# A change to a kernel

A Trainium2 kernel in raw Bass for eight cores. Each change is traced through the code before it is run; then its result is given, and at the end why.

## The inputs

From the reference program:

~~~python
kernel_name = 'mk_prb_d1_jaxref_1024_5dbbf7'
~~~

The reference program's inputs, by name, type and shape, before any split over the cores:

~~~text
L0_attn_x: float32 [32, 2048, 1024]
L0_attn_w_in: float32 [3072, 1024]
L0_attn_w_out: float32 [1024, 1024]
L0_ffn_weight_q: int8 [1024, 1024]
L0_ffn_weight_scale: float32 [1024]
L0_ffn_bias: float32 [1024]
~~~

## The kernel

This version passes the check below. Parts that the changes do not touch are left out, as marked.

~~~python
import numpy as np
import ml_dtypes
import concourse.bass as bass
import concourse.mybir as mybir
from concourse.bass_utils import run_bass_kernel_spmd
from contextlib import ExitStack
F32 = mybir.dt.float32
BF16 = mybir.dt.bfloat16
I8 = mybir.dt.int8
U32 = mybir.dt.uint32
ALU = mybir.AluOpType
AF = mybir.ActivationFunctionType
AX = mybir.AxisListType.X
BF = ml_dtypes.bfloat16
H = 16
E = 1024
TOK = 512
NCORES = 8
SEQ = 2048
SLOPES = [2.0 ** (-(h + 1) * 8.0 / H) for h in range(H)]
MAGIC = 12582912.0
SCALE = 0.125
NE = 7
CENTER = 32.0
NPB = 5
PAIR2 = 3
NXR = 3
ENGS = ("sync", "tensor", "vector", "scalar", "gpsimd")
SEM_OF = {"tensor": "T", "vector": "V", "scalar": "S", "gpsimd": "G"}
TILES = [4, 0, 1, 2, 3]
STEPS = 5
SLOTS = 8
PV_BEAT = {0: 4, 1: 4, 2: 5, 3: 5, 4: 6}
PV_BEAT_ODD = {0: 4, 1: 4, 2: 5, 3: 5, 4: 5}
PER_BLOCK = STEPS * SLOTS
PLAN = [
# ... lines 37 to 46 left out
    [("V", 0, 1), ("V", 0, 2), ("V", 0, 3), None, None],
    [None, ("K", 2, 0), ("Q", 2, 0), ("V", 1, 0), None],
    [None, ("K", 3, 0), ("Q", 3, 0), ("V", 1, 1), None],
    [("V", 1, 2), ("K", 4, 0), ("Q", 4, 0), ("V", 1, 3), None],
    [None, ("K", 5, 0), ("Q", 5, 0), None, None],
    [None, ("K", 6, 0), None, ("Q", 6, 0), None],
    [None, ("K", 7, 0), ("Q", 7, 0), None, None],
    PLAN[7],
]
XN_LOAD = {(0, 0): 0, (1, 0): 1, (2, 0): 2, (3, 0): 3}
XN_STAT = {(1, 1): 0, (2, 1): 1, (3, 1): 2, (4, 1): 3}
XN_NORM = {(1, 2): 0, (2, 2): 1, (3, 2): 2, (4, 2): 3}
XN_AMAX = {(1, 4): 0, (2, 4): 1, (3, 4): 2, (4, 4): 3}
XN_TURN_DMA = (5, 4)
XN_SCALES = (5, 0)
XR_LOAD_OWN = {(5, 0): 0, (7, 0): 1, (7, 3): 2}
XQ_MAKE_OWN = {(7, 1): 0}
XQ_TURN_OWN = {(7, 3): 0}
XR_LOAD = {(3, 3): 3}
XQ_MAKE = {(0, 2): 1, (1, 3): 2, (4, 2): 3}
XB_MAKE = {(0, 1): 0, (2, 3): 1, (4, 3): 2, (5, 2): 3}
XQ_TURN = {(0, 4): 1, (3, 2): 2, (4, 4): 3}
FROWS_AT = (2, 0)
LAST_SLOT = [("FO", 0, 0), ("FO", 0, 1), ("FO", 1, 0), ("FO", 1, 1), ("FO", 2, 0)]
END_PLAN = {(0, 0): ("F", 2, 1), (0, 2): ("F", 3, 0), (0, 3): ("F", 3, 1), (0, 4): ("P", 0, 0),
            (1, 0): ("P", 0, 1), (1, 1): ("P", 1, 0), (1, 2): ("P", 1, 1), (1, 3): ("P", 2, 0),
            (1, 4): ("P", 2, 1), (2, 0): ("P", 3, 0), (2, 1): ("P", 3, 1)}
LAST_LOAD = {(0, 1): 0, (0, 2): 1, (5, 0): 2, (6, 3): 3}
LAST_MAKE = {(4, 4): 0, (5, 3): 1, (6, 4): 2, (7, 2): 3}
LAST_TURN = {(5, 2): 0, (6, 3): 1, (7, 2): 2, (7, 4): 3}
LAST_BIAS = {(5, 2): 0, (6, 1): 1, (7, 1): 2}
END_BIAS = (0, 0)
FIRST_NORM = {(1, 0): 0, (1, 1): 1, (1, 2): 2, (1, 3): 3}
FIRST_TURN = {(1, 4): 0, (2, 0): 1, (2, 1): 2, (2, 2): 3}
FIRST_WEIGHTS = {(2, 4): (8, 9, 10, 11, 12, 13, 14, 15)}
FIRST_MEAN = {(2, 0): 0, (2, 1): 1, (2, 2): 2, (2, 3): 3}
FIRST_AMAX = {(0, 1): 0, (0, 2): 1, (0, 3): 2, (0, 4): 3}
FIRST_SCALES = (1, 0)
SECOND_LOAD = {(0, 3): 0, (0, 4): 1, (1, 0): 2, (1, 1): 3}
SECOND_STAT = {(1, 4): 0, (2, 1): 1, (2, 4): 2, (3, 2): 3}
SECOND_NORM = {(2, 0): 0, (2, 2): 1, (3, 0): 2, (3, 3): 3}
SECOND_AMAX = {(2, 2): 0, (2, 4): 1, (3, 2): 2, (3, 4): 3}
SECOND_TURN = (4, 1)
STORE_STEP = 2
def _split3(x):
    out = []
    rest = np.asarray(x, np.float64)
    for _ in range(3):
        part = rest.astype(np.float32).astype(BF)
        out.append(part)
        rest = rest - part.astype(np.float64)
    return out
def _host_constants():
    c = {}
    c["ident"] = np.eye(128, dtype=BF)
    jj = np.arange(128)[None, :]
    pp = np.arange(128)[:, None]
    tri = np.zeros((128, 256), BF)
    tri[:, 0:128] = np.where(jj > pp, 0.0, 1.0).astype(BF)
# ... lines 106 to 109 left out
    for h in range(2 * PAIR2):
        s8 = 8.0 * SLOPES[h]
        keys = _split3(-s8 * (pos + CENTER + 256.0))
        for slot in range(2):
            sign = 1.0 if slot == 0 else -1.0
            off = _split3(np.full(512, sign * s8 * 256.0))
            rows = [np.full(512, s8).astype(BF)] + keys + off
            for r in range(NE):
                er[h % 2, r, slot, h // 2] = rows[r]
    c["erows"] = er.reshape(2, NE, 2 * PAIR2 * 512)
    kb = np.zeros((128, H - 2 * PAIR2, 8), np.float32)
# ... lines 121 to 127 left out
    for v, (qrow, sign) in enumerate([(np.zeros(512, BF), 1.0), (q, -1.0), (q, 1.0)]):
        rows = [qrow] + [one] * 3 + [(one * BF(sign)).astype(BF)] * 3
        for r in range(NE):
            fr[v, r, :] = rows[r][None, :]
    c["frows"] = fr.reshape(3, NE, 1024)
    return c
class Prog:
    def __init__(self, sem_names):
        self.ops = {e: [] for e in ENGS}
        self.cnt = {s: 0 for s in sem_names}
    def op(self, eng, fn, waits=(), inc=True):
        sem = SEM_OF[eng] if inc else None
        self.ops[eng].append((fn, list(waits), sem, 1))
        if sem is None:
            return None
        self.cnt[sem] += 1
        return (sem, self.cnt[sem])
    def dma(self, eng, dst, src, sem, waits=()):
        self.ops[eng].append((lambda e, d=dst, s=src: e.dma_start(out=d, in_=s), list(waits), sem, 16))
        self.cnt[sem] += 16
        return (sem, self.cnt[sem])
    def turn(self, dst, src, sem, waits=()):
        self.ops["sync"].append((lambda e, d=dst, s=src: e.dma_start_transpose(d, s), list(waits), sem, 16))
        self.cnt[sem] += 16
        return (sem, self.cnt[sem])
    def emit(self, block, sems):
        for eng_name in ENGS:
            ops_list = self.ops[eng_name]
            deco = {"sync": block.sync, "tensor": block.tensor, "vector": block.vector,
                    "scalar": block.scalar, "gpsimd": block.gpsimd}[eng_name]
            def body(eng, ops_list=ops_list):
                seen = {}
                for fn, waits, sem, amt in ops_list:
                    for (s, v) in waits:
                        if v > seen.get(s, 0):
                            eng.wait_ge(sems[s], v)
                            seen[s] = v
                    inst = fn(eng)
                    if sem is not None:
                        inst.then_inc(sems[sem], amt)
            deco(body)
def build_nc(n_seq=4, n_blk=4):
    nc = bass.Bass("TRN2", target_bir_lowering=False)
    NT = n_seq * n_blk
    def dram(name, shape, dt, kind="ExternalInput"):
        return nc.dram_tensor(name, shape, dt, kind=kind).ap()
    xh = dram("x", [NT * TOK, E], F32)
    outh = dram("out", [NT * TOK, E], F32, "ExternalOutput")
    w2h = dram("w2", [16, 128, 1024], F32)
    wvh = dram("wv", [2, 128, 4096], F32)
# ... lines 178 to 187 left out
    with ExitStack() as ctx:
        def sb(name, shape, dt):
            return ctx.enter_context(nc.sbuf_tensor(name, shape, dt))
        wv_sb = sb("wv_sb", [128, 2 * 8 * 512], BF16)
        wout_sb = sb("wout_sb", [128, 8 * 1024], BF16)
        wq_sb = sb("wq_sb", [128, 8 * 1024], BF16)
# ... lines 194 to 197 left out
        tri_sb = sb("tri_sb", [128, 256], BF16)
        xpre = [sb(f"xpre{i}", [128, 1024], F32) for i in range(2)]
        xn = [sb(f"xn{i}", [128, 1024], BF16) for i in range(4)]
        xres = [sb(f"xres{i}", [128, 1024], F32) for i in range(3)]
        xqt = sb("xqt", [128, 512], F32)
        xq = sb("xq", [128, 1024], BF16)
        xqfm = [sb(f"xqfm{i}", [128, 1024], BF16) for i in range(2)]
        xnfm = [sb(f"xnfm{i}", [128, 8 * 512], BF16) for i in range(2)]
        qa = sb("qa", [128, 4 * 512], BF16)
        qb = sb("qb", [128, 4 * 512], BF16)
# ... lines 208 to 214 left out
        ofm = [sb(f"ofm{i}", [128, 8 * 512], BF16) for i in range(2)]
        rbuf = sb("r", [128, 512], F32)
        ubuf = [sb(f"u{i}", [128, 512], F32) for i in range(4)]
        small = sb("small", [128, 126], F32)
        small_at = 0
        def cut(n, w):
            nonlocal small_at
            o = small_at
            small_at += n * w
            return [small[:, o + i * w:o + (i + 1) * w] for i in range(n)]
        stbn = cut(4, 12)
        mv = cut(4, 2)
        veps = cut(4, 1)
        negm = cut(3, 4)
        rstd = cut(3, 4)
        amx = cut(2, 4)
        xs = cut(3, 4)
        rxs = cut(1, 4)[0]
        alpha = cut(3, 4)
        mhalf = cut(1, 1)[0]
        nmr = cut(1, 4)[0]
        def ps(name, cols):
            return ctx.enter_context(nc.psum_tensor(name, [128, cols], F32))
        sc = [ps(f"sc{i}", 1024) for i in range(2)]
        oa = ps("oa", 512)
        ob = ps("ob", 512)
        dn = [ps(f"dn{i}", 512) for i in range(2)]
        dma_sems = (["TN", "TQ0", "TQ1", "C", "CK", "CI", "CW", "CB", "XS2", "XS3", "WV0", "WV1", "WO", "WQ", "EA", "EB", "FA", "FB"]
                    + [f"W{i}" for i in range(4)] + [f"WB{i}" for i in range(16)] + [f"WG{i}" for i in range(4)] + [f"WS{i}" for i in range(4)]
                    + [f"XP{i}" for i in range(2)] + [f"XR{i}" for i in range(NXR)]
                    + [f"ST{i}" for i in range(8)])
        sem_names = ["T", "V", "S", "G"] + dma_sems
        sems = {s: ctx.enter_context(nc.semaphore(s)) for s in sem_names}
        P = Prog(sem_names)
        def kslot(h, slot, c0, w):
            t = ka if h % 2 == 0 else kb
            o = (slot * PAIR2 + h // 2) * 512 + c0
            return t[:, o:o + w]
        def k2slot(p, slot):
            o = (slot * (8 - PAIR2) + p - PAIR2) * 512
            return k2[:, o:o + 512]
        def q2tile(p):
            return q2[:, 512 * (p % 2):512 * (p % 2) + 512]
        def qtile(h, buf, c0, w):
            t = qa if h % 2 == 0 else qb
            return t[:, buf * 512 + c0:buf * 512 + c0 + w]
        def vlhs(h, slot, tc):
            o = ((slot * 4 + tc) * 8 + h // 2) * 192
            return vst[:, o:o + 128] if h % 2 == 0 else vst[:, o + 64:o + 192]
        def vdst(slot, tc, half):
            o = ((slot * 4 + tc) * 8 + half * 4) * 192
            v = vst[:, o:o + 768].rearrange("p (a h d) -> p a h d", a=4, h=3)
            return v[:, :, 0:3:2, :]
        def rows_of(t, tc):
            r = t * TOK + tc * 128
            return slice(r, r + 128)
        dn_free = [[], []]
        dn_next = 0
        sc_free = [[], []]
        o_free = []
        p_free = [[] for _ in range(NPB)]
        r_free = []
        u_free = [[] for _ in range(8)]
        wqk_free = [[] for _ in range(4)]
        wb_free = [[], []]
        wqk_ready = {}
        w2bf_done = {}
        k_done = {}
        q_done = {}
        v_done = {}
        k_seen = {}
        q_seen = {}
        v_seen = {}
        f_ready = {}
        ofm_done = {}
        ofm_free = [[], []]
        xnfm_ready = {}
        xnfm_free = [[], []]
        xpre_ready = {}
        xpre_free = [[], []]
        xn_ready = {}
        xn_free = [[] for _ in range(4)]
        xres_ready = {}
        xres_free = [[] for _ in range(NXR)]
        xb_ready = {}
        xq_ready = {}
        xq_free = []
        xqt_free = []
        xqfm_ready = {}
        xqfm_free = [[], []]
        stats = {}
        u_ready = {}
        sc_done = {}
# ... lines 308 to 312 left out
        after = []
        last_adds = []
        def xsrc(t, tc):
            if tc < 2 or t > 1:
                return xpre[tc % 2]
            return xres[tc - 2 + t]
        ci_tok = P.dma("sync", ident_sb[:, :], identh, "CI")
        for tc in range(4):
            xpre_ready[(0, tc)] = P.dma("sync", xsrc(0, tc)[:, :], xh[rows_of(0, tc), :],
                                        f"XP{tc}" if tc < 2 else f"XS{tc}")
        z = []
        for t_, r0, r1 in [(ka, 64, 128), (kb, 0, 64)]:
            z.append(P.op("scalar", lambda e, a=t_, r0=r0, r1=r1: e.memzero(a[r0:r1, :])))
        for t_, r0, r1 in [(qa, 64, 128), (qb, 0, 64)]:
            z.append(P.op("scalar", lambda e, a=t_, r0=r0, r1=r1: e.memzero(a[r0:r1, :])))
        e_tok = [P.dma("sync", ka[64:64 + NE, :], erowh[0], "EA", waits=[z[0]]),
                 P.dma("sync", kb[0:NE, :], erowh[1], "EB", waits=[z[1]])]
        def load_frows(buf, variant, waits):
            a = P.dma("sync", qa[64:64 + NE, buf * 512:buf * 512 + 1024], frowh[variant], "FA", waits=waits)
            b = P.dma("sync", qb[0:NE, buf * 512:buf * 512 + 1024], frowh[variant], "FB")
            return [a, b]
        f_odd = load_frows(2, 2, [z[2], z[3]])
        f_even = load_frows(0, 0, f_odd)
        for buf in range(2):
            f_ready[buf] = f_even
            f_ready[2 + buf] = f_odd
        c_tok = P.dma("sync", tri_sb[:, :], trih, "C")
        kb_tok = P.dma("sync", kbias_sb[:, :], kbiash, "CK")
        late_c = {}
        def load_late_constants():
            late_c["wsb"] = P.dma("sync", wsb_sb[:, :], wsbh, "CW")
            late_c["biasb"] = P.dma("sync", biasb_sb[:, :], biasbh, "CB")
        QK = [(k, p) for p in range(8) for k in ("K", "Q")]
        def fc_of(seq):
            kind, p = QK[seq % 16]
            return 8 + p if kind == "K" else p
        def wtile(seq):
            if seq < 16:
                t_ = wq_sb if seq < 8 else wout_sb
                return t_[:, 1024 * (seq % 8):1024 * (seq % 8) + 1024]
            return wqk[seq % 4][:, :]
        def load_first(seq, waits=()):
            wqk_ready[seq] = P.dma("gpsimd", wtile(seq), w2h[fc_of(seq)], f"WB{seq}", waits=waits)
        def load_wqk(seq):
            if not 16 <= seq < 16 * NT:
                return
            i = seq % 4
            if seq < 32:
                waits = wqk_free[i] + ([w2bf_done[seq - 4]] if seq >= 20 else [])
                wqk_ready[seq] = P.dma("gpsimd", wqk[i][:, :], w2h[fc_of(seq)], f"WG{i}", waits=waits)
            else:
                waits = list(wqk_free[i])
                if seq < 48:
                    waits += [w2bf_done[seq - 16], w2bf_done[28 + i]]
                wqk_ready[seq] = P.dma("sync", wqk[i][:, :], w2bf[fc_of(seq)], f"W{i}", waits=waits)
        def store_wqk(seq):
            if 16 <= seq < 32:
                w2bf_done[seq] = P.dma("sync", w2bf[fc_of(seq)], wqk[seq % 4][:, :], f"WS{seq % 4}",
                                       waits=[wqk_ready[seq]])
# ... lines 372 to 377 left out
        def load_wv0():
            wv_tok.append(P.dma("gpsimd", wv_sb[:, 0:4096], wvh[0], "WV0"))
        def set_ones():
            vones = vst[:, :].rearrange("p (a c) -> p a c", c=192)[:, :, 64:128]
            ones_tok.append(P.op("gpsimd", lambda e: e.memset(vones, 1.0)))
        def load_wv1():
            wv_tok.append(P.dma("gpsimd", wv_sb[:, 4096:8192], wvh[1], "WV1"))
        def load_wq():
            late_w["wq"] = P.dma("gpsimd", wq_sb[:, :], wqh, "WQ", waits=wb_free[0] + xnfm_ready[1])
        def load_wout():
            late_w["wout"] = P.dma("gpsimd", wout_sb[:, :], wouth, "WO", waits=wb_free[1] + xnfm_ready[1])
        def xn_load(t, tc):
            if (t, tc) not in xpre_ready:
                i = tc % 2
                if t == 1 and tc >= 2:
                    sem, free = f"XR{tc - 1}", xres_free[tc - 1]
                else:
                    sem, free = f"XP{i}", xpre_free[i]
                xpre_ready[(t, tc)] = P.dma("sync", xsrc(t, tc)[:, :], xh[rows_of(t, tc), :], sem, waits=free)
        def xn_stat(t, tc):
            i, g = tc % 4, t % 3
            x = xsrc(t, tc)
            P.op("vector", lambda e: e.bn_stats(out=stbn[i][:, 0:6], in_=x[:, 0:512]),
                 waits=[xpre_ready[(t, tc)]], inc=False)
            v = P.op("vector", lambda e: e.bn_stats(out=stbn[i][:, 6:12], in_=x[:, 512:1024]))
            v = P.op("vector", lambda e: e.bn_aggr(out=mv[i][:, :], in_=stbn[i][:, :]), waits=[v])
            n = P.op("gpsimd", lambda e: e.tensor_scalar(
                out=negm[g][:, tc:tc + 1], in0=mv[i][:, 0:1], scalar1=-1.0, scalar2=0.0,
                op0=ALU.mult, op1=ALU.add), waits=[v])
            d = P.op("gpsimd", lambda e: e.tensor_scalar(
                out=x[:, :], in0=x[:, :], scalar1=negm[g][:, tc:tc + 1], scalar2=1.0,
                op0=ALU.add, op1=ALU.mult), waits=[n])
            stats[("d", t, tc)] = d
            ve = P.op("gpsimd", lambda e: e.tensor_scalar(
                out=veps[i][:, :], in0=mv[i][:, 1:2], scalar1=1e-5, scalar2=1.0,
                op0=ALU.add, op1=ALU.mult))
            stats[("rstd", t, tc)] = P.op("gpsimd", lambda e: e.tensor_tensor(
                out=rstd[g][:, tc:tc + 1], in0=veps[i][:, :], in1=mhalf[:, :], op=ALU.pow),
                waits=[ve, g_half])
        def xn_first(tc):
            x = xsrc(0, tc)
            P.op("vector", lambda e: e.bn_stats(out=stbn[tc][:, 0:6], in_=x[:, 0:512]),
                 waits=[xpre_ready[(0, tc)]], inc=False)
            v = P.op("vector", lambda e: e.bn_stats(out=stbn[tc][:, 6:12], in_=x[:, 512:1024]))
            v = P.op("vector", lambda e: e.bn_aggr(out=mv[tc][:, :], in_=stbn[tc][:, :]), waits=[v])
            ve = P.op("gpsimd", lambda e: e.tensor_scalar(
                out=veps[tc][:, :], in0=mv[tc][:, 1:2], scalar1=1e-5, scalar2=1.0,
                op0=ALU.add, op1=ALU.mult), waits=[v])
            n = P.op("gpsimd", lambda e: e.tensor_scalar(
                out=negm[0][:, tc:tc + 1], in0=mv[tc][:, 0:1], scalar1=-1.0, scalar2=0.0,
                op0=ALU.mult, op1=ALU.add))
            r = P.op("gpsimd", lambda e: e.tensor_tensor(
                out=rstd[0][:, tc:tc + 1], in0=veps[tc][:, :], in1=mhalf[:, :], op=ALU.pow),
                waits=[ve, g_half])
            m = P.op("gpsimd", lambda e: e.tensor_tensor(
                out=nmr[:, tc:tc + 1], in0=negm[0][:, tc:tc + 1], in1=rstd[0][:, tc:tc + 1], op=ALU.mult),
                waits=[n, r])
            stats[("n", tc)] = n
            stats[("rstd", 0, tc)] = r
            xn_ready[(0, tc)] = P.op("scalar", lambda e: e.activation(
                out=xn[tc][:, :], in_=x[:, :], func=AF.Identity, bias=nmr[:, tc:tc + 1],
                scale=rstd[0][:, tc:tc + 1]), waits=[m])
        def xn_less_mean(tc):
            x = xsrc(0, tc)
            stats[("d", 0, tc)] = P.op("gpsimd", lambda e: e.tensor_scalar(
                out=x[:, :], in0=x[:, :], scalar1=negm[0][:, tc:tc + 1], scalar2=1.0,
                op0=ALU.add, op1=ALU.mult), waits=[stats[("n", tc)], xn_ready[(0, tc)]])
        def xn_norm(t, tc):
            i, g = tc % 4, t % 3
            x = xsrc(t, tc)
            tok = P.op("gpsimd", lambda e: e.tensor_scalar(
                out=xn[tc][:, :], in0=x[:, :], scalar1=rstd[g][:, tc:tc + 1], scalar2=1.0,
                op0=ALU.mult, op1=ALU.mult),
                waits=[stats[("rstd", t, tc)], stats[("d", t, tc)]] + xn_free[tc])
            xn_ready[(t, tc)] = tok
        def xn_amax(t, tc):
            i, g = tc % 4, t % 3
            x = xsrc(t, tc)
            tok = P.op("vector", lambda e: e.tensor_reduce(
                out=amx[t % 2][:, tc:tc + 1], in_=x[:, :], axis=AX, op=ALU.max,
                apply_absolute_value=True), waits=[stats[("d", t, tc)]])
            if t <= 1 and tc >= 2:
                xres_free[tc - 2 + t][:] = [tok, xn_ready[(t, tc)]]
            else:
                xpre_free[tc % 2][:] = [tok, xn_ready[(t, tc)]]
            stats[("amx", t, tc)] = tok
        def xn_scales(t):
            g = t % 3
            v = P.op("vector", lambda e: e.tensor_tensor(
                out=rxs[:, :], in0=amx[t % 2][:, :], in1=rstd[g][:, :], op=ALU.mult),
                waits=[stats[("rstd", t, 3)], stats[("amx", t, 3)]])
            v = P.op("vector", lambda e: e.tensor_scalar(
                out=xs[g][:, :], in0=rxs[:, :], scalar1=1e-6, scalar2=1.0 / 127.0,
                op0=ALU.max, op1=ALU.mult), waits=[v])
            v = P.op("vector", lambda e: e.reciprocal(out=rxs[:, :], in_=xs[g][:, :]), waits=[v])
            v = P.op("vector", lambda e: e.tensor_tensor(
                out=alpha[g][:, :], in0=rxs[:, :], in1=rstd[g][:, :], op=ALU.mult), waits=[v])
            stats[("alpha", t)] = v
        def turn(src, ready):
            nonlocal dn_next
            b = dn_next % 2
            dn_next += 1
            bank = dn[b][:, :].bitcast(BF16)
            tok = None
            for ec in range(8):
                tok = P.op("tensor", lambda e, ec=ec: e.transpose(
                    bank[:, 128 * ec:128 * (ec + 1)], src[:, 128 * ec:128 * (ec + 1)], ident_sb[:, :]),
                    waits=(ready + [ci_tok] + dn_free[b]) if ec == 0 else (), inc=(ec == 7))
            return b, bank, tok
        def xn_turn_dma(t):
            for tc in range(4):
                dst = xnfm[t % 2][:, :].rearrange("p (a b) -> p a b", b=512)[:, :, 128 * tc:128 * (tc + 1)]
                tok = P.turn(dst, xn[tc][:, :], "TN", [xn_ready[(t, tc)]] + xnfm_free[t % 2])
            for tc in range(4):
                xn_free[tc] = [tok]
            xnfm_ready[t] = [tok]
        def xn_turn(t, tc):
            b, bank, tok = turn(xn[tc], [xn_ready[(t, tc)]])
            xn_free[tc] = [tok]
            def evac():
                dst = xnfm[t % 2][:, :].rearrange("p (a b) -> p a b", b=512)[:, :, 128 * tc:128 * (tc + 1)]
                src = bank.rearrange("p (a b) -> p a b", a=8)
                if tc == 3:
                    s = P.op("scalar", lambda e: e.copy(out=dst, in_=src), waits=[tok])
                else:
                    s = P.op("vector", lambda e: e.tensor_copy(out=dst, in_=src), waits=[tok])
                dn_free[b] = [s]
                xnfm_ready.setdefault(t, []).append(s)
            after.append(evac)
        def xres_of(t, tc):
            if t == NT - 1 and tc < 2:
                return xpre[tc], xpre_free[tc], f"XP{tc}"
            i = (4 * t + (tc - 2 if t == NT - 1 else tc)) % NXR
            return xres[i], xres_free[i], f"XR{i}"
        def xr_load(t, tc):
            buf, free, sem = xres_of(t, tc)
            xres_ready[(t, tc)] = P.dma("sync", buf[:, :], xh[rows_of(t, tc), :], sem, waits=free)
        def xq_make(t, tc):
            buf, g = xres_of(t, tc)[0], t % 3
            for hf in range(2):
                cols = slice(512 * hf, 512 * hf + 512)
                a = P.op("gpsimd", lambda e, cols=cols: e.tensor_scalar(
                    out=xqt[:, :], in0=buf[:, cols], scalar1=negm[g][:, tc:tc + 1],
                    scalar2=alpha[g][:, tc:tc + 1], op0=ALU.add, op1=ALU.mult),
                    waits=[xres_ready[(t, tc)], stats[("alpha", t)]] + xqt_free)
                v = P.op("gpsimd", lambda e: e.tensor_scalar(
                    out=xqt[:, :], in0=xqt[:, :], scalar1=1.0, scalar2=MAGIC,
                    op0=ALU.mult, op1=ALU.add), waits=[a])
                v = P.op("gpsimd", lambda e, cols=cols: e.tensor_scalar(
                    out=xq[:, cols], in0=xqt[:, :], scalar1=1.0, scalar2=-MAGIC,
                    op0=ALU.mult, op1=ALU.add), waits=[v] + xq_free)
                xqt_free[:] = [v]
            xq_ready[(t, tc)] = v
            stats[("taken", t, tc)] = a
        def xq_bias(t, tc):
            buf = xres_of(t, tc)[0]
            for q in range(4):
                cols = slice(256 * q, 256 * q + 256)
                xb_ready[(t, tc)] = P.op("gpsimd", lambda e, cols=cols: e.tensor_tensor(
                    out=buf[:, cols], in0=buf[:, cols], in1=biasb_sb[:, cols], op=ALU.add),
                    waits=[late_c["biasb"], stats[("taken", t, tc)]])
        def xq_turn(t, tc):
            dst = xqfm[tc % 2][:, :].rearrange("p (a b) -> p a b", a=8)
            tok = P.turn(dst, xq[:, :], f"TQ{tc % 2}", [xq_ready[(t, tc)]] + xqfm_free[tc % 2])
            xq_free[:] = [tok]
            xqfm_ready[(t, tc)] = tok
        def group(n, lhs, rhs, waits):
            nonlocal dn_next
            b = dn_next % 2
            dn_next += 1
            tok = None
            for k in range(n):
                tok = P.op("tensor", lambda e, k=k: e.matmul(
                    out=dn[b][:, :], lhsT=lhs(k), rhs=rhs(k), start=(k == 0), stop=(k == n - 1)),
                    waits=(waits + dn_free[b]) if k == 0 else (), inc=(k == n - 1))
            return b, tok
        def group_kq(kind, t, p):
            seq = 16 * t + QK.index((kind, p))
            w = wtile(seq)
            b, tok = group(8, lambda k: w[:, 128 * k:128 * (k + 1)],
                           lambda k: xnfm[t % 2][:, 512 * k:512 * (k + 1)],
                           [wqk_ready[seq]] + xnfm_ready[t])
            if seq >= 16:
                wqk_free[seq % 4] = [tok]
            else:
                wb_free[seq // 8] = [tok]
            xnfm_free[t % 2] = [tok]
            if seq + 4 >= 32:
                load_wqk(seq + 4)
            def evac():
                if 20 <= seq + 4 < 32:
                    load_wqk(seq + 4)
                if p >= PAIR2:
                    if kind == "K":
                        dst, old = k2slot(p, t % 2), k_seen.get((t % 2, p), [])
                    else:
                        dst, old = q2tile(p), q_seen.get(("q2", p % 2), [])
                    v = P.op("vector", lambda e: e.tensor_copy(out=dst, in_=dn[b][:, :]), waits=[tok] + old)
                    dn_free[b] = [v]
                    (k_done if kind == "K" else q_done)[(t, p)] = [v]
                    return
                if kind == "K":
                    o = ((t % 2) * PAIR2 + p) * 512
                    da, db = ka[0:64, o:o + 512], kb[64:128, o:o + 512]
                    old = k_seen.get((t % 2, p), [])
                else:
                    buf = 2 * (t % 2) + p % 2
                    da, db = qa[0:64, buf * 512:buf * 512 + 512], qb[64:128, buf * 512:buf * 512 + 512]
                    old = q_seen.get(buf, [])
                s = P.op("scalar", lambda e: e.copy(out=da, in_=dn[b][0:64, :]), waits=[tok] + old)
                v = P.op("vector", lambda e: e.tensor_copy(out=db, in_=dn[b][64:128, :]), waits=[tok] + old)
                dn_free[b] = [s, v]
                (k_done if kind == "K" else q_done)[(t, p)] = [s, v]
            after.append(evac)
        def group_v(t, half, tc):
            b, tok = group(8, lambda k: xnfm[t % 2][:, 512 * k + 128 * tc:512 * k + 128 * (tc + 1)],
                           lambda k: wv_sb[:, 4096 * half + 512 * k:4096 * half + 512 * (k + 1)],
                           [wv_tok[half]] + xnfm_ready[t])
            xnfm_free[t % 2] = [tok]
            def evac():
                old = v_seen.get((t % 2, half), [])
                s2 = P.op("scalar", lambda e: e.copy(
                    out=vdst(t % 2, tc, half), in_=dn[b][:, :].rearrange("p (a h d) -> p a h d", a=4, h=2)),
                    waits=[tok] + old)
                dn_free[b] = [s2]
                v_done[(t, half)] = s2
            after.append(evac)
        def u_of(t, tc, half):
            i = 2 * tc + half
            if t == NT - 1 and tc >= 2:
                return i, xn[i - 4][:, :].bitcast(F32)
            return i % 4, ubuf[i % 4][:, :]
        def group_f(t, tc, half):
            b, tok = group(8, lambda k: xqfm[tc % 2][:, 128 * k:128 * (k + 1)],
                           lambda k: wq_sb[:, 1024 * k + 512 * half:1024 * k + 512 * (half + 1)],
                           [xqfm_ready[(t, tc)], late_w["wq"]])
            xqfm_free[tc % 2] = [tok]
            ui, u = u_of(t, tc, half)
            g = t % 3
            cols = slice(512 * half, 512 * half + 512)
            def evac():
                v = P.op("vector", lambda e: e.scalar_tensor_tensor(
                    out=u[:, :], in0=dn[b][:, :], scalar=xs[g][:, tc:tc + 1],
                    in1=wsb_sb[:, cols], op0=ALU.mult, op1=ALU.mult),
                    waits=(xn_free[ui - 4] if ui >= 4 else []) + [tok, late_c["wsb"]] + u_free[ui])
                dn_free[b] = [v]
                u_ready[(t, tc, half)] = v
                if t == NT - 1:
                    last_adds.append((t, tc, half))
            after.append(evac)
        def add_rows(t, tc, half, ready):
            _, u = u_of(t, tc, half)
            buf, free, _ = xres_of(t, tc)
            for q in range(2):
                a = P.op("gpsimd", lambda e, q=q: e.tensor_tensor(
                    out=u[:, 256 * q:256 * q + 256], in0=u[:, 256 * q:256 * q + 256],
                    in1=buf[:, 512 * half + 256 * q:512 * half + 256 * q + 256], op=ALU.add),
                    waits=[ready, xb_ready[(t, tc)]])
            free[:] = [a]
            return a
        def group_p(t, tc, half):
            of = ofm[t % 2]
            b, tok = group(8, lambda k: of[:, 512 * k + 128 * tc:512 * k + 128 * (tc + 1)],
                           lambda k: wout_sb[:, 1024 * k + 512 * half:1024 * k + 512 * (half + 1)],
                           [ofm_done[(t, 7)], late_w["wout"]])
            ofm_free[t % 2] = [tok]
            ui, u = u_of(t, tc, half)
            cols = slice(512 * half, 512 * half + 512)
            def evac():
                v = P.op("vector", lambda e: e.tensor_tensor(
                    out=u[:, :], in0=dn[b][:, :], in1=u[:, :], op=ALU.add),
                    waits=[tok, u_ready[(t, tc, half)]])
                dn_free[b] = [v]
                a = v if t == NT - 1 else add_rows(t, tc, half, v)
                st = P.dma("sync", outh[rows_of(t, tc), 512 * half:512 * half + 512], u[:, :],
                           f"ST{ui}", waits=[a])
                u_free[ui] = [st]
            after.append(evac)
        def dense(t, item):
# ... lines 657 to 659 left out
            if kind in ("K", "Q", "V"):
                if 0 <= t < NT:
                    group_v(t, a, c) if kind == "V" else group_kq(kind, t, a)
            elif kind in ("K+", "Q+", "V+"):
                if t + 1 < NT:
                    group_v(t + 1, a, c) if kind == "V+" else group_kq(kind[0], t + 1, a)
            elif kind == "FO":
# ... lines 667 to 669 left out
        def parts(t, j):
            first = t % n_blk == 0
            if j == 4:
                return [(4, 0, 512)]
            if j == 3:
                return [] if first else [(3, 0, 512)]
            cut = 128 * (j + 1)
            return ([] if first else [(j, 0, cut)]) + [(j + 5, cut, 512)]
        def key_of(t, c):
            return (t % 2, c - 4) if c >= 4 else ((t - 1) % 2, c)
        def scores(b, t, p, j):
            todo = parts(t, j)
            if not todo:
                return
            buf = 2 * (t % 2) + p % 2
            waits = (sc_free[b % 2] + k_done[(t, p)] + q_done[(t, p)] + f_ready[buf] + e_tok)
            tok = None
            for hp in range(2):
                h = 2 * p + hp
                for (c, c0, c1) in todo:
                    slot, tc = key_of(t, c)
                    last = hp == 1 and c == todo[-1][0]
                    tok = P.op("tensor", lambda e, h=h, slot=slot, tc=tc, c0=c0, c1=c1, hp=hp: e.matmul(
                        out=sc[b % 2][:, 512 * hp + c0:512 * hp + c1],
                        lhsT=kslot(h, slot, 128 * tc, 128), rhs=qtile(h, buf, c0, c1 - c0),
                        start=True, stop=True), waits=waits, inc=last)
                    waits = ()
            sc_done[b] = tok
            q_seen[buf] = [tok]
            for slot in range(2):
                k_seen[(slot, p)] = [tok]
        def scores2(b, t, p, j):
# ... lines 702 to 708 left out
            for (c, c0, c1) in todo:
                slot, tc = key_of(t, c)
                for hp in range(2):
                    r = slice(64 * hp, 64 * hp + 64)
                    tok = P.op("tensor", lambda e, r=r, slot=slot, tc=tc, c0=c0, c1=c1, hp=hp: e.matmul(
                        out=sc[b % 2][:, 512 * hp + c0:512 * hp + c1],
# ... lines 715 to 737 left out
        def exps(b, t, j):
            todo = parts(t, j)
            if not todo:
                return
            c0 = todo[0][1]
            pt = pbuf[b % NPB][:, :].rearrange("p (h c) -> p h c", h=2)[:, :, c0:512]
            st = sc[b % 2][:, :].rearrange("p (h c) -> p h c", h=2)[:, :, c0:512]
            exp_done[b] = P.op("scalar", lambda e: e.activation(out=pt, in_=st, func=AF.Exp, scale=SCALE),
                               waits=[sc_done[b]] + p_free[b % NPB])
            sc_free[b % 2] = [exp_done[b]]
# ... lines 748 to 787 left out
        def den(t, p, tok):
            r = rbuf
            P.op("scalar", lambda e: e.activation(out=r[0:64, :], in_=oa[64:128, :], func=AF.Ln),
                 waits=[tok] + r_free, inc=False)
            s = P.op("scalar", lambda e: e.activation(out=r[64:128, :], in_=ob[0:64, :], func=AF.Ln))
            return P.op("scalar", lambda e: e.activation(out=r[:, :], in_=r[:, :], func=AF.Exp, scale=-1.0),
                        waits=[s])
        def norm(t, p, tok):
            r = rbuf
            dst = ofm[t % 2]
            old = ofm_free[t % 2] if p == 0 else []
            P.op("vector", lambda e: e.tensor_tensor(
                out=dst[0:64, 512 * p:512 * (p + 1)], in0=oa[0:64, :], in1=r[0:64, :], op=ALU.mult),
                waits=[tok] + old, inc=False)
            v = P.op("vector", lambda e: e.tensor_tensor(
                out=dst[64:128, 512 * p:512 * (p + 1)], in0=ob[64:128, :], in1=r[64:128, :], op=ALU.mult))
            o_free[:] = [v]
            r_free[:] = [v]
            ofm_done[(t, p)] = v
        last_mask = None
        for t in range(-1, NT + 1):
            for slot in range(SLOTS):
                for i in range(STEPS):
                    b = PER_BLOCK * (t + 1) + STEPS * slot + i
                    at = (slot, i)
                    own = 0 <= t < NT
                    j = TILES[i]
                    halves = own and slot >= PAIR2
# ... lines 816 to 834 left out
                    if own:
# ... lines 836 to 841 left out
                        if j in n_tiles:
                            beat = b - i + (PV_BEAT_ODD if halves and slot % 2 else PV_BEAT)[i]
                            pv_plan.setdefault(beat, []).append((b, t, slot, j, j == n_tiles[-1]))
                    if t == NT:
                        if at in END_PLAN:
                            dense(t, END_PLAN[at])
                    else:
                        dense(t, LAST_SLOT[i] if t == NT - 1 and slot == 7 else (PLAN_0 if t == 0 else PLAN)[slot][i])
                    if 0 < t + 1 < NT and at == (SECOND_TURN if t == 0 else XN_TURN_DMA):
                        xn_turn_dma(t + 1)
                    if t + 1 == 0 and at in FIRST_TURN:
                        xn_turn(0, FIRST_TURN[at])
                    load_at, make_at, turn_at = (
                        (LAST_LOAD, LAST_MAKE, LAST_TURN) if t == NT - 1
                        else (XR_LOAD_OWN, XQ_MAKE_OWN, XQ_TURN_OWN))
                    if own and at in turn_at:
                        xq_turn(t, turn_at[at])
                    if 0 <= t - 1 < NT - 1 and at in XQ_TURN:
                        xq_turn(t - 1, XQ_TURN[at])
                    for (bp, tp, pp, jp, lastp) in pv_plan.pop(b, []):
# ... lines 862 to 865 left out
                    if t + 1 == 0:
# ... lines 867 to 880 left out
                        if at in FIRST_MEAN:
                            xn_less_mean(FIRST_MEAN[at])
                    elif t + 1 < NT:
                        load, stat, norm_at, amax, scales_at = (
                            (SECOND_LOAD, SECOND_STAT, SECOND_NORM, SECOND_AMAX, XN_SCALES) if t == 0
# ... lines 886 to 889 left out
                            xn_scales(0)
                        if at in load:
                            xn_load(t + 1, load[at])
                        if at in stat:
                            xn_stat(t + 1, stat[at])
                        if at in norm_at:
                            xn_norm(t + 1, norm_at[at])
                        if at in amax:
                            xn_amax(t + 1, amax[at])
                        if at == scales_at:
                            xn_scales(t + 1)
                    if own and at in load_at:
                        xr_load(t, load_at[at])
                    if own and at in make_at:
                        xq_make(t, make_at[at])
                    if 0 <= t - 1 < NT - 1:
                        if at in XR_LOAD:
                            xr_load(t - 1, XR_LOAD[at])
                        if at in XQ_MAKE:
                            xq_make(t - 1, XQ_MAKE[at])
                        if at in XB_MAKE:
                            xq_bias(t - 1, XB_MAKE[at])
                    for item in [k for k in last_adds if (k[0], k[1]) in xb_ready]:
                        last_adds.remove(item)
                        u_ready[item] = add_rows(*item, u_ready[item])
                    if t == NT - 1 and at in LAST_BIAS:
                        xq_bias(t, LAST_BIAS[at])
                    if t == NT and at == END_BIAS:
                        xq_bias(t - 1, 3)
                    if t == 0 and at == (1, 0):
                        for seq in range(16, 20):
                            load_wqk(seq)
                    if t == 0 and at == (6, 0):
                        for seq in range(16, 20):
                            store_wqk(seq)
                    if t == 1 and slot < 6 and i == STORE_STEP:
                        for seq in range(20 + 2 * slot, 22 + 2 * slot):
                            store_wqk(seq)
                    if t == 0 and at == (2, 0):
                        load_late_constants()
                    if t == 0 and at == (5, 1):
                        load_wq()
                    if t == 0 and at == (7, 0):
                        load_wout()
                    if own and at == FROWS_AT and t % 2 == 1 and t + 1 < NT:
                        fr = load_frows(0, 0 if (t + 1) % n_blk == 0 else 1, q_seen[0] + q_seen[1])
                        f_ready[0] = f_ready[1] = fr
        for f in after:
            f()
        P.ops["sync"].append((lambda e: e.nop(), [(s, P.cnt[s]) for s in dma_sems if P.cnt[s]], None, 1))
        block = ctx.enter_context(nc.Block())
        P.emit(block, sems)
    return nc
def _shard_inputs(L0_attn_x, L0_attn_w_in, L0_attn_w_out, L0_ffn_weight_q,
                  L0_ffn_weight_scale, L0_ffn_bias, n_seq=4, n_cores=NCORES):
    x = np.ascontiguousarray(np.asarray(L0_attn_x, np.float32))
# ... lines 946 to 967 left out
def kernel(L0_attn_x, L0_attn_w_in, L0_attn_w_out, L0_ffn_weight_q,
           L0_ffn_weight_scale, L0_ffn_bias):
    in_maps = _shard_inputs(L0_attn_x, L0_attn_w_in, L0_attn_w_out,
                            L0_ffn_weight_q, L0_ffn_weight_scale, L0_ffn_bias)
    nc = build_nc(n_seq=4, n_blk=4)
    res = run_bass_kernel_spmd(nc, in_maps, core_ids=list(range(NCORES)))
    out = np.concatenate([r["out"].reshape(4, SEQ, E) for r in res.results], axis=0)
    return np.ascontiguousarray(out.astype(np.float32))
~~~

## The check

Each version is built for the chip and then run in the instruction-level simulator with its race detector on. The run must end, and the outputs must be finite and agree with the reference within bounds. A version can fail by a data race, a semaphore race, a deadlock, NaN or inf, wrong values, a read of memory that it has not written, or a refusal by the build. The simulator fills memory that was never written with NaN and refuses most reads of bytes that still belong to an earlier tile. The race detector takes semaphore waits and drains, with what follows from them, as order. Queue order serves between TensorE's matmuls and transposes, except in the row-tile case below; on another engine it does not order a compute instruction's write after an earlier compute instruction's read, whatever the distance. It also counts as data races, when nothing orders them, two engines on one PSUM bank and 32-partition quadrant, reads included; two matmuls from different row tiles of one tiling mode into one bank and quadrant; and two Pool instructions in which different Q7 cores both read or both write the same 16 partitions, the cores being counted from each operand's start partition. A wait on an engine's compute instruction covers its earlier compute instructions. Most reads of SBUF or PSUM bytes last written under another tensor's name are refused, padding included.

## Change 1, to the kernel above

~~~diff
--- before.py
+++ after.py
@@ -71,11 +71,10 @@
 END_PLAN = {(0, 0): ("F", 2, 1), (0, 2): ("F", 3, 0), (0, 3): ("F", 3, 1), (0, 4): ("P", 0, 0),
             (1, 0): ("P", 0, 1), (1, 1): ("P", 1, 0), (1, 2): ("P", 1, 1), (1, 3): ("P", 2, 0),
             (1, 4): ("P", 2, 1), (2, 0): ("P", 3, 0), (2, 1): ("P", 3, 1)}
-LAST_LOAD = {(0, 1): 0, (0, 2): 1, (5, 0): 2, (6, 3): 3}
-LAST_MAKE = {(4, 4): 0, (5, 3): 1, (6, 4): 2, (7, 2): 3}
-LAST_TURN = {(5, 2): 0, (6, 3): 1, (7, 2): 2, (7, 4): 3}
-LAST_BIAS = {(5, 2): 0, (6, 1): 1, (7, 1): 2}
-END_BIAS = (0, 0)
+LAST_LOAD = {(0, 1): 0, (0, 2): 1, (1, 3): 2, (1, 4): 3}
+LAST_MAKE = {(3, 4): 0, (4, 4): 1, (5, 4): 2, (6, 3): 3}
+LAST_TURN = {(4, 2): 0, (5, 2): 1, (6, 2): 2, (7, 1): 3}
+LAST_BIAS = {(4, 3): 0, (5, 2): 1, (6, 1): 2, (7, 1): 3}
 FIRST_NORM = {(1, 0): 0, (1, 1): 1, (1, 2): 2, (1, 3): 3}
 FIRST_TURN = {(1, 4): 0, (2, 0): 1, (2, 1): 2, (2, 2): 3}
 FIRST_WEIGHTS = {(2, 4): (8, 9, 10, 11, 12, 13, 14, 15)}
@@ -239,7 +238,7 @@
         oa = ps("oa", 512)
         ob = ps("ob", 512)
         dn = [ps(f"dn{i}", 512) for i in range(2)]
-        dma_sems = (["TN", "TQ0", "TQ1", "C", "CK", "CI", "CW", "CB", "XS2", "XS3", "WV0", "WV1", "WO", "WQ", "EA", "EB", "FA", "FB"]
+        dma_sems = (["TN", "TQ0", "TQ1", "TL0", "TL1", "TL2", "TL3", "C", "CK", "CI", "CW", "CB", "XS2", "XS3", "WV0", "WV1", "WO", "WQ", "EA", "EB", "FA", "FB"]
                     + [f"W{i}" for i in range(4)] + [f"WB{i}" for i in range(16)] + [f"WG{i}" for i in range(4)] + [f"WS{i}" for i in range(4)]
                     + [f"XP{i}" for i in range(2)] + [f"XR{i}" for i in range(NXR)]
                     + [f"ST{i}" for i in range(8)])
@@ -277,6 +276,7 @@
         u_free = [[] for _ in range(8)]
         wqk_free = [[] for _ in range(4)]
         wb_free = [[], []]
+        wv_free = [[], []]
         wqk_ready = {}
         w2bf_done = {}
         k_done = {}
@@ -505,14 +505,38 @@
                 xnfm_ready.setdefault(t, []).append(s)
             after.append(evac)
         def xres_of(t, tc):
-            if t == NT - 1 and tc < 2:
-                return xpre[tc], xpre_free[tc], f"XP{tc}"
-            i = (4 * t + (tc - 2 if t == NT - 1 else tc)) % NXR
+            if t == NT - 1:
+                if tc < 2:
+                    return xpre[tc], xpre_free[tc], f"XP{tc}"
+                return wv_sb[:, 2048 * (tc - 2):2048 * (tc - 1)].bitcast(F32), wv_free[0], f"XS{tc}"
+            i = (4 * t + tc) % NXR
             return xres[i], xres_free[i], f"XR{i}"
         def xr_load(t, tc):
             buf, free, sem = xres_of(t, tc)
             xres_ready[(t, tc)] = P.dma("sync", buf[:, :], xh[rows_of(t, tc), :], sem, waits=free)
+        def xqfm_of(t, tc):
+            if t == NT - 1:
+                return wv_sb[:, 4096 + 1024 * tc:5120 + 1024 * tc], wv_free[1]
+            return xqfm[tc % 2][:, :], xqfm_free[tc % 2]
+        def xq_make_last(tc):
+            t = NT - 1
+            buf, g = xres_of(t, tc)[0], t % 3
+            for hf in range(2):
+                cols = slice(512 * hf, 512 * hf + 512)
+                tmp = xn[hf][:, :].bitcast(F32)
+                a = P.op("vector", lambda e, cols=cols, tmp=tmp: e.tensor_scalar(
+                    out=tmp, in0=buf[:, cols], scalar1=negm[g][:, tc:tc + 1],
+                    scalar2=alpha[g][:, tc:tc + 1], op0=ALU.add, op1=ALU.mult),
+                    waits=[xres_ready[(t, tc)], stats[("alpha", t)]] + xn_free[hf] + xnfm_free[NT % 2])
+                v = P.op("vector", lambda e, hf=hf, tmp=tmp: e.tensor_scalar(
+                    out=xnfm[NT % 2][:, 1024 * tc + 512 * hf:1024 * tc + 512 * hf + 512], in0=tmp,
+                    scalar1=MAGIC, scalar2=MAGIC, op0=ALU.add, op1=ALU.subtract), waits=[a])
+            xq_ready[(t, tc)] = v
+            stats[("taken", t, tc)] = a
         def xq_make(t, tc):
+            if t == NT - 1:
+                xq_make_last(tc)
+                return
             buf, g = xres_of(t, tc)[0], t % 3
             for hf in range(2):
                 cols = slice(512 * hf, 512 * hf + 512)
@@ -537,9 +561,13 @@
                     out=buf[:, cols], in0=buf[:, cols], in1=biasb_sb[:, cols], op=ALU.add),
                     waits=[late_c["biasb"], stats[("taken", t, tc)]])
         def xq_turn(t, tc):
-            dst = xqfm[tc % 2][:, :].rearrange("p (a b) -> p a b", a=8)
-            tok = P.turn(dst, xq[:, :], f"TQ{tc % 2}", [xq_ready[(t, tc)]] + xqfm_free[tc % 2])
-            xq_free[:] = [tok]
+            dst, free = xqfm_of(t, tc)
+            dst = dst.rearrange("p (a b) -> p a b", a=8)
+            src = xnfm[NT % 2][:, 1024 * tc:1024 * tc + 1024] if t == NT - 1 else xq[:, :]
+            tok = P.turn(dst, src, f"TL{tc}" if t == NT - 1 else f"TQ{tc % 2}",
+                         [xq_ready[(t, tc)]] + free)
+            if t < NT - 1:
+                xq_free[:] = [tok]
             xqfm_ready[(t, tc)] = tok
         def group(n, lhs, rhs, waits):
             nonlocal dn_next
@@ -594,6 +622,7 @@
                            lambda k: wv_sb[:, 4096 * half + 512 * k:4096 * half + 512 * (k + 1)],
                            [wv_tok[half]] + xnfm_ready[t])
             xnfm_free[t % 2] = [tok]
+            wv_free[half][:] = [tok]
             def evac():
                 old = v_seen.get((t % 2, half), [])
                 s2 = P.op("scalar", lambda e: e.copy(
@@ -608,10 +637,12 @@
                 return i, xn[i - 4][:, :].bitcast(F32)
             return i % 4, ubuf[i % 4][:, :]
         def group_f(t, tc, half):
-            b, tok = group(8, lambda k: xqfm[tc % 2][:, 128 * k:128 * (k + 1)],
+            rows, free = xqfm_of(t, tc)
+            b, tok = group(8, lambda k: rows[:, 128 * k:128 * (k + 1)],
                            lambda k: wq_sb[:, 1024 * k + 512 * half:1024 * k + 512 * (half + 1)],
                            [xqfm_ready[(t, tc)], late_w["wq"]])
-            xqfm_free[tc % 2] = [tok]
+            if t < NT - 1:
+                free[:] = [tok]
             ui, u = u_of(t, tc, half)
             g = t % 3
             cols = slice(512 * half, 512 * half + 512)
@@ -914,8 +945,6 @@
                         u_ready[item] = add_rows(*item, u_ready[item])
                     if t == NT - 1 and at in LAST_BIAS:
                         xq_bias(t, LAST_BIAS[at])
-                    if t == NT and at == END_BIAS:
-                        xq_bias(t - 1, 3)
                     if t == 0 and at == (1, 0):
                         for seq in range(16, 20):
                             load_wqk(seq)
~~~

### Trace

**Step 1. The diff in order.**
- Schedule tables: loads of last-block tiles 2 and 3 move to (1,3) and (1,4). Makes go to (3,4), (4,4), (5,4), (6,3), turns to (4,2), (5,2), (6,2), (7,1), and biases to (4,3), (5,2), (6,1), (7,1). `END_BIAS` goes.
- `dma_sems`: adds TL0..TL3.
- `wv_free`: new list, one entry per half of `wv_sb`.
- `xres_of`: for t=15, tc≥2, the residual row lives in `wv_sb[:, 0:4096]` viewed as F32, on semaphores XS2/XS3.
- `xqfm_of`: for t=15 the transposed rows live in `wv_sb[:, 4096:8192]`.
- `xq_make_last`: quantization on VectorE, scratch in `xn[0]`/`xn[1]` as F32, result in `xnfm[0]`.
- `xq_turn`, `group_f`: use these new places.
- `group_v`: records `wv_free[half]`.
- Main loop: the final bias call goes.

**Step 2. Table order, with NT=16 and t=15.** Within a beat, the turn code precedes the make code, which precedes the bias code. Tile 0: make (3,4), turn (4,2), bias (4,3). Tile 1: (4,4), (5,2), (5,2). Tile 2: (5,4), (6,2), (6,1). Tile 3: (6,3), (7,1), (7,1). Each turn finds `xq_ready`, and each bias finds `stats[("taken", ...)]`. Loads at (0,1), (0,2), (1,3), (1,4) precede every make. With tile 3's bias at (7,1), the removed call at t=16 leaves no missing `xb_ready`. No dictionary key is missing.

**Step 3. Semaphores.** The list grows by 4 to 63 DMA names plus 4 engine names, 67 in all, against the 256 the Trainium skill gives per NeuronCore in its overview. TL0..TL3 each get one transpose and one wait target of 16. XS2 and XS3 carried tile (0,2)/(0,3) at 16 and now reach 32. Could the second increment meet the old wait? The new DMA waits `wv_free[0]`, a TensorE token from block 15, long after the vector wait `xpre_ready[(0, tc)]` in `xn_first` on whose results every block's attention chain depends. It is ordered after it.

**Step 4. Does the load into `wv_sb[:, 0:4096]` overwrite weights still wanted?** `wv_free[half][:] = [tok]` holds the latest half-0 V group. Tile loads at (1,3) and (1,4) wait for it. Must all half-0 groups of block 15 have been emitted by then? Half 0 serves pairs 0 to 3. Slot 0 puts own tile c=7 (tc=3) at i=3, with `PV_BEAT[3]` = 5, so its PV is emitted at (1,0) and needs those V rows. `V+` for t+1=16 is barred by `if t + 1 < NT`. TensorE order makes the last token cover the earlier groups. The list is copied by `list(waits)`, so the later `free[:] = [a]` in `add_rows` changes nothing already recorded.

**Step 5. The same for half 1 and the turn at (4,2).** Turns write `wv_sb[:, 4096+1024*tc : 5120+1024*tc]`; tile 3 ends at 8192. Half 1 serves pairs 4 to 7, first used by slot 4's PV at beat 4, so its V groups are needed by (4,4). `PLAN_0` emits the last one, `("V", 1, 3)`, at (3,3). Most of `PLAN`, used at t=15, is left out, so whether its last half-1 group precedes (4,2) is not guessed. The printed lines force it only by about (4,4). This remains open, with no printed line showing a late group. If they are earlier, the wait `[xq_ready] + free` orders the write.

**Step 6. Scratch `xn[hf]` as F32.** 1024 BF16 give 512 F32, matching `cols`. Prior readers are block 15's TN transposes, issued at t=14 (5,4). `xn_free[hf]` is the last TN token, the full count, and it is waited on.

Reuse across tiles: does make(1)'s `a` on `xn[0]` overtake make(0)'s read? Queue order alone is not enough on VectorE. Call one make's four instructions a0, v0, a1, v1. v1 waits a1, whose count exceeds v0's, so v0 is complete before anything queued after v1. In make(1), v0' waits a0', which is later than v1, so v1's read of `xn[1]` is complete before a1'. The `waits=[a]` lines close both.

**Step 7. `xn[0]` is also an output buffer.** `u_of` gives (15,2,0) index 4, that is `xn[0]`, and (15,2,1) `xn[1]`. Could the evacuation write while make(3), at (6,3), still reads it? Group (15,2,0) is last in `LAST_SLOT`, at (7,4). Its wait `dn_free[b]` names a vector evacuation of the group two before it, ("FO",1,0) at (7,2), emitted after make(3). A wait on that vector count covers make(3), and the evacuation waits the group's `tok`. This also covers the write after write. Index 5 comes later still.

**Step 8. `xnfm[0]` as source.** `NT % 2` = 0, while block 15 uses `xnfm[1]`. The last readers are block 14's K, Q and V groups; `xnfm_free[0]` holds the last of them and is waited on. Nothing turns into `xnfm[0]` at t=15. Columns 1024*tc+512*hf run from 0 to 4096 without overlap. The transpose waits the second half's `v`, covering the first.

**Step 9. Operands and arithmetic.** Pointer scalars `negm[0]` and `alpha[0]` (15%3=0) are both F32 `[128,1]`. The `alpha` token waited `rstd(15,3)` on GpSimd, which follows the `negm` writes. Per the Trainium skill's VectorE page, compute is FP32; adding then subtracting MAGIC rounds to an integer as the former separate instructions did, and values to 127 are exact in BF16. The FP32 view starts at even BF16 offsets 0 and 2048. Bytes are read under the name `wv_sb`, which their DMA also wrote.

**Step 10. Bias and sums.** `xq_bias` on GpSimd rewrites `buf` after `taken`, the second half's `a`, covering both vector reads. `add_rows` waits `xb_ready` and the evacuation. For block 15, `last_adds` replaces `u_ready` before the P groups, which start at t=16 (0,4). Only part of `dense` and the flush of `after` is unseen there.

**Step 11. Transposes and `group_f`.** All transposes stay on the SyncE queue, one stream, so the DMA page's warning about two streams does not apply. `free[:] = [tok]` for t<15 edits separate lists, already copied into waits. For t=15 each tile has its own rows, so nothing has to be freed. All waits name earlier-emitted instructions, so no cycle arises.

**Step 12. Forecast.** No fault follows from the printed lines. The riskiest new access is the transpose into the second half of `wv_sb` at (4,2), closed by `wv_free[half][:] = [tok]` provided the unseen `PLAN` has emitted its half-1 V groups. A late group there would be a data race first. A pass is expected.

Verdict before the run: it passes the check (chance of passing: 83 in 100).

### Result

The version passed the check. It also gave the right result on a Trainium2 chip.

## Why change 1 passed

A near version failed with a semaphore race:

~~~text
SemaphoreRace: PE (I-11631) waits for semaphore $105 TQ0 >= 480, which can be met by SP (I-1176) (incremented it to 480) and also by SP (I-1185) (incremented it to 496): on hardware the wait may pass after either.
~~~

From that version to this one:

~~~diff
--- before.py
+++ after.py
@@ -239,5 +239,5 @@
         ob = ps("ob", 512)
         dn = [ps(f"dn{i}", 512) for i in range(2)]
-        dma_sems = (["TN", "TQ0", "TQ1", "C", "CK", "CI", "CW", "CB", "XS2", "XS3", "WV0", "WV1", "WO", "WQ", "EA", "EB", "FA", "FB"]
+        dma_sems = (["TN", "TQ0", "TQ1", "TL0", "TL1", "TL2", "TL3", "C", "CK", "CI", "CW", "CB", "XS2", "XS3", "WV0", "WV1", "WO", "WQ", "EA", "EB", "FA", "FB"]
                     + [f"W{i}" for i in range(4)] + [f"WB{i}" for i in range(16)] + [f"WG{i}" for i in range(4)] + [f"WS{i}" for i in range(4)]
                     + [f"XP{i}" for i in range(2)] + [f"XR{i}" for i in range(NXR)]
@@ -565,5 +565,6 @@
             dst = dst.rearrange("p (a b) -> p a b", a=8)
             src = xnfm[NT % 2][:, 1024 * tc:1024 * tc + 1024] if t == NT - 1 else xq[:, :]
-            tok = P.turn(dst, src, f"TQ{tc % 2}", [xq_ready[(t, tc)]] + free)
+            tok = P.turn(dst, src, f"TL{tc}" if t == NT - 1 else f"TQ{tc % 2}",
+                         [xq_ready[(t, tc)]] + free)
             if t < NT - 1:
                 xq_free[:] = [tok]
@@ -641,5 +642,6 @@
                            lambda k: wq_sb[:, 1024 * k + 512 * half:1024 * k + 512 * (half + 1)],
                            [xqfm_ready[(t, tc)], late_w["wq"]])
-            free[:] = [tok]
+            if t < NT - 1:
+                free[:] = [tok]
             ui, u = u_of(t, tc, half)
             g = t % 3
~~~

The easiest place to break was the completion count of block 15's transposes. TQ0 gains 16 for each of tiles 0 and 2, so blocks 0 to 14 bring it to 2 × 15 × 16 = 480. The wait for `TQ0 >= 480` is therefore `group_f(14, 2, …)` waiting for the turn at (3, 2). The increment to 496 is the next turn on TQ0, block 15's tile 0 at (4, 2).

Before the change, that turn waited on `xqfm_free[0]`, a list holding the matmul group that had consumed tile 2. So 496 could not come before PE's wait on 480 was over. The change moves block 15's rows into `wv_sb`, and `free` becomes `wv_free[1]`, a V-group token. Nothing then orders the new turn behind PE's wait, or behind the completion of the turn that this wait counts.

The near version kept `f"TQ{tc % 2}"` and failed with exactly that pair. Here `f"TL{tc}" if t == NT - 1 else f"TQ{tc % 2}"` gives each of the four turns its own semaphore, with one increment of 16 and one awaited value; TQ0 ends at 480.

The rule comes from the message and the Trainium skill's DMA page: with two DMAs in flight on one semaphore, the later one's early engine increments can fill the earlier one's count.

The trace in hindsight. The forecast was right. Step 3 decided it with "TL0..TL3 each get one transpose and one wait target of 16", but no step noticed that the move away from `xqfm` drops the wait which had kept TQ0 safe. Step 12 ranked the `wv_sb` write as riskiest instead.

Step 5 is loose in "so its V groups are needed by (4,4)": own tiles with tc 2 and 3 stand at i=2 and i=3, where `PV_BEAT` is 5, so slot 4's PV reads those V rows only at (5,0).

Step 3 is too broad in "every block's attention chain depends": `xn_first` serves block 0 only, and later sequences do not use its rows. Its conclusion holds because TensorE's block 0 transposes waited for `xn_ready[(0, tc)]`, and block 15's V groups follow them in TensorE's queue.

Steps 4 and 5 rested on left-out `PLAN` and PV lines, and step 7 on the unseen flush of `after`. The pass settles step 5's open doubt: the simulator found no unordered write over the half-1 weights.

To carry over. When a DMA's destination moves to a new buffer but keeps its semaphore, check whether the wait dropped with the old buffer was also what kept the next increment behind an earlier wait on that semaphore, or behind the increments which that wait counts; either order is enough.
